# A change to a kernel

A Trainium2 kernel in raw Bass. Each change is traced through the code before it is run; then its result is given, and at the end why.

## The inputs

From the reference program:

~~~python
kernel_name = 'mk_conv_seq_d4_conv_nchw256_r2_3ae6a3'
~~~

The reference program's inputs, by name, type and shape:

~~~text
x: float32 [4, 128, 96, 96]
L0_conv_mag_w: float32 [128, 128]
L0_conv_mag_b: float32 [128]
L0_conv_phase_w: float32 [256, 256]
L0_conv_phase_b: float32 [256]
L0_conv_mag_gamma: float32 [128]
L0_conv_mag_beta: float32 [128]
L0_conv_mag_mean: float32 [128]
L0_conv_mag_var: float32 [128]
L0_conv_phase_gamma: float32 [256]
L0_conv_phase_beta: float32 [256]
L0_conv_phase_mean: float32 [256]
L0_conv_phase_var: float32 [256]
L0_conv_alpha: float32 [1]
L1_conv_cv1_w: float32 [64, 128]
L1_conv_cv1_b: float32 [64]
L1_conv_scale_w: float32 [1, 64, 1, 1]
L1_conv_in_proj_w: float32 [128, 64]
L1_conv_conv_w: float32 [64, 1, 3, 3]
L1_conv_conv_b: float32 [64]
L1_conv_x_proj_w: float32 [4, 10, 64]
L1_conv_dt_w: float32 [4, 64, 8]
L1_conv_dt_b: float32 [4, 64]
L1_conv_A_logs: float32 [256, 1]
L1_conv_Ds: float32 [256]
L1_conv_ln_g: float32 [64]
L1_conv_ln_b: float32 [64]
L1_conv_out_proj_w: float32 [64, 64]
L1_conv_cv2_w: float32 [128, 64]
L1_conv_cv2_b: float32 [128]
L2_conv_cpe1_w: float32 [128, 1, 3, 3]
L2_conv_cpe1_b: float32 [128]
L2_conv_n1_g: float32 [128]
L2_conv_n1_b: float32 [128]
L2_conv_inproj_w: float32 [128, 128]
L2_conv_inproj_b: float32 [128]
L2_conv_actproj_w: float32 [128, 128]
L2_conv_actproj_b: float32 [128]
L2_conv_dwc_w: float32 [128, 1, 3, 3]
L2_conv_dwc_b: float32 [128]
L2_conv_qk_w: float32 [128, 256]
L2_conv_qk_b: float32 [256]
L2_conv_lepe_w: float32 [128, 1, 3, 3]
L2_conv_lepe_b: float32 [128]
L2_conv_outproj_w: float32 [128, 128]
L2_conv_outproj_b: float32 [128]
L2_conv_cpe2_w: float32 [128, 1, 3, 3]
L2_conv_cpe2_b: float32 [128]
L2_conv_n2_g: float32 [128]
L2_conv_n2_b: float32 [128]
L2_conv_fc1_w: float32 [128, 512]
L2_conv_fc1_b: float32 [512]
L2_conv_fc2_w: float32 [512, 128]
L2_conv_fc2_b: float32 [128]
L3_conv_weight: float32 [128, 128, 3, 3]
~~~

## The kernel

This version passes the check below. Parts that the changes do not touch are left out, as marked.

~~~python
from contextlib import ExitStack
import numpy as np
import concourse.bass as bass
from concourse import mybir
F32 = mybir.dt.float32
BF16 = mybir.dt.bfloat16
ACT = mybir.ActivationFunctionType
ALU = mybir.AluOpType
ds = bass.ds
P = 128
CM = 64
ROWS = 8
HALF = ROWS // 2
BANK = 512
CREDIT = 3
HEADS = 8
RANK = 8
EPS = 1e-5
TAPS = [(0, 0), (0, -1), (0, 1), (-1, 0), (1, 0), (-1, -1), (-1, 1), (1, -1), (1, 1)]
TERM_TAPS = (1, 2)
VECTOR_TAPS = (3, 4, 5, 6)
CHAIN = 1 + len(TERM_TAPS) + len(VECTOR_TAPS)
# ... lines 23 to 29 stand in the diff
    return 3 * (tap[0] + 1) + tap[1] + 1
def pipelined(eng, count, stages):
    deepest = max(lag for lag, _ in stages)
    def step(t, parity, whole):
        for lag, stage in stages:
            if whole or 0 <= t - lag < count:
                stage(t - lag, (parity - lag) % 2)
    start = min(deepest + 1, count)
    pairs = (count - 1 - start) // 2
    for t in range(start):
        step(t, t % 2, False)
    if pairs >= 2:
        with eng.Fori(0, pairs, 1) as k:
            for u in range(2):
                step(2 * k + (start + u), (start + u) % 2, True)
        start += 2 * pairs
    for t in range(start, count + deepest):
        step(t, t % 2, False)
def build(nc, t, out):
    B, _, S, _ = t["x"].shape
    NB = S // ROWS
    N = S * S
    BLK = ROWS * S
    HC = HALF * S
    SP = S + 2
# ... lines 55 to 60 stand in the diff
        return i * (NB * each) + (b * each + step)
    def landed(i, b, p):
        return i * (8 * NB) + (b * 8 + (16 - 8 * p))
    ctx = ExitStack()
    with ctx:
        def sb(name, shape, dt=F32):
            return ctx.enter_context(nc.sbuf_tensor(name, shape, dt))
        def sem(name):
            return ctx.enter_context(nc.semaphore(name))
        psum = ctx.enter_context(nc.psum_tensor("psum", [P, 8, BANK], F32))
        def pair(bank):
            return psum[:, bank:bank + 2, 0:HC]
        def rows_of(ap):
            return ap.rearrange("p a (r w) -> p a r w", w=S)
        R = [sb(f"region{k}", [P, REGION]) for k in range(4)]
        def padded(k):
            return R[k][:, 0:SP * SP].rearrange("p (h w) -> p h w", w=SP)
        def flat(k, b):
# ... lines 79 to 86 stand in the diff
            return R[k][:, n * BLK:(n + 1) * BLK]
        def halves(ap):
            return ap.rearrange("p (a c) -> p a c", a=2)
        def by_rows(ap):
            return ap.rearrange("p (a r w) -> p a r w", a=2, w=S)
        names = {}
        def mat(name, cols=P, rows=P, dt=F32):
            names[name] = sb("m_" + name, [rows, cols], dt)
            return names[name]
# ... lines 96 to 103 left out
        same_half = mat("same_half")
        dwl1 = mat("dwl1")
        w_dt = [mat(f"w_dt{n}") for n in range(2)]
        w_B = [mat(f"w_B{n}") for n in range(2)]
        w_C = [mat(f"w_C{n}") for n in range(2)]
# ... lines 109 to 115 stand in the diff
        kv, kv_rot, kmean = mat("kv"), mat("kv_rot"), mat("kmean")
        fc1 = mat("fc1", 4 * P)
# ... lines 118 to 127 stand in the diff
            width += groups[name] if name in groups else 1
        host_width = at[CHIP_COLS[0]]
        cols = sb("cols", [P, width])
        def col(name, n=0, rows=slice(0, P)):
            return cols[rows, at[name] + n:at[name] + n + 1]
        def tap_weight(conv, tap):
            return col("taps", 9 * convs.index(conv) + tap_column(tap))
        def chain_tap(eng, i, conv, n, k, tile_of):
            def stage(b, p):
                tgt = by_row(tile_of(p))
                eng.wait_ge(tap_done[n - 1], tapped(i, conv, b))
                eng.scalar_tensor_tensor(out=tgt, in0=prow(k, b, *TAPS[n]), scalar=tap_weight(conv, TAPS[n]), in1=tgt,
                                         op0=ALU.mult, op1=ALU.add).then_inc(tap_done[n], 1)
            return stage
        def chain_tile(conv, n, p):
            return region_tile(0, 2 * n + p) if conv == "cpe2" else tile((0, 4, 6)[n] + p)
        block_signals = []
        def signal(name, owner):
            s = sem(name)
            block_signals.append((s, owner))
            return s
        setup_loaded = sem("setup_loaded")
        late_loaded = sem("late_loaded")
        setup_vec = sem("setup_vec")
        setup_act = sem("setup_act")
        setup_pe = sem("setup_pe")
        ready = sem("ready")
        x_in = [sem(f"x_in{n}") for n in range(2)]
# ... lines 156 to 191 left out
        e2_v = signal("e2_v", "a")
# ... lines 193 to 203 left out
        f1_tab = [sem(f"f1_tab{n}") for n in range(2)]
        image_begun = sem("image_begun")
        kv_pe = sem("kv_pe")
        kv_vec = sem("kv_vec")
# ... lines 208 to 211 left out
        f2_qc = signal("f2_qc", "g")
        f2_qs = signal("f2_qs", "g")
        f2_den = signal("f2_den", "p")
        f2_log = signal("f2_log", "a")
# ... lines 216 to 221 stand in the diff
        f2_ta = signal("f2_ta", "g")
# ... lines 223 to 228 stand in the diff
        g_x3 = signal("g_x3", "v")
        g_tap7 = signal("g_tap7", "v")
        g_t = signal("g_t", "v")
        g_yc = signal("g_yc", "p")
# ... lines 233 to 240 left out
        h_store = [sem(f"h_store{n}") for n in range(2)]
        borders = sem("borders")
        term_done = {n: sem(f"term_done{n}") for n in TERM_TAPS}
        tap_done = [sem(f"tap_done{n}") for n in range(CHAIN)]
        l0_steps = sem("l0_steps")
        l0_join = sem("l0_join")
        setup_steps = sem("setup_steps")
        def credit(eng, owner):
            for s, o in block_signals:
                if o == owner:
                    eng.sem_inc(s, CREDIT * (4 if s is g_fc1 or s is g_gelu else 1))
            for n, s in enumerate(tap_done):
                if owner == ("a" if n == 0 else "g" if n in TERM_TAPS else "v"):
                    eng.sem_inc(s, CREDIT)
        def all_done(eng, i, *signals):
            eng.wait_ge(ready, 1)
            for s in signals:
                k = 4 if s is g_fc1 or s is g_gelu else 1
                eng.wait_ge(s, i * (NB * k) + (NB + CREDIT) * k)
# ... lines 260 to 271 left out
        w3_nat = R[2][:, 0:9 * P]
        w3_T = R[2][:, 9 * P:18 * P]
        raw_in = R[3][:, 128:256]
        raw_act = R[3][:, 256:384]
        raw_fc1 = R[3][:, 384:896]
# ... lines 277 to 283 stand in the diff
            (cv1, t["cv1_w"]), (opj2[:, 0:64], t["out_proj"]), (opj2[:, 64:128], t["out_proj"]), (cv2T, t["cv2T"]),
            (raw_in, t["inproj_w"]), (raw_act, t["actproj_w"]), (raw_fc1, t["fc1_w"]),
            (fc2[:, :].rearrange("p (j o) -> p j o", j=4), t["fc2_w"].rearrange("(j p) o -> p j o", p=P)),
            (w_q[:, :], t["qk_w"][:, 0:P]), (w_k[:, :], t["qk_w"][:, P:2 * P]),
            (w_out[:, :], t["outproj_w"]), (kb_row, t["kb_row"]), (half_ones, t["c_half"]),
# ... lines 289 to 296 left out
        for sweep in range(2):
            for half in range(2):
                for what in range(2):
                    c0 = P * (2 * sweep + what) + CM * half
# ... lines 301 to 304 left out
        def by_row(ap):
            return ap.rearrange("p (r w) -> p r w", w=S)
        def is_first(b):
            return isinstance(b, int) and b == 0
# ... lines 309 to 319 left out
        def signs():
            return R[1][:, :].bitcast(BF16)[:, 0:SP * SP].rearrange("p (h w) -> p h w", w=SP)
        def pad_rows(k, b, parts, up=0):
            return padded(k)[parts, ds(ROWS * b + (1 - up), ROWS), 1:1 + S].rearrange("p (a r) w -> p a r w", a=2)
# ... lines 324 to 329 stand in the diff
        pair_sum = [R[2][:, (8 + 2 * p) * QUARTER:(10 + 2 * p) * QUARTER] for p in range(2)]
        quad_sum = [quarter(12 + p) for p in range(2)]
        low_pos = [quarter(14 + p) for p in range(2)]
        low_wide = [R[2][:, (16 + 2 * p) * QUARTER:(18 + 2 * p) * QUARTER] for p in range(2)]
        high = [R[2][:, 5 * BLK + p * 9 * S:5 * BLK + (p + 1) * 9 * S].rearrange("p (r w) -> p r w", w=S)
# ... lines 335 to 343 left out
        def _(sp):
            for dst, src in loads:
                sp.dma_start(dst, src).then_inc(setup_loaded, 16)
            sp.wait_ge(setup_vec, 1)
            for dst, src in late_loads:
                sp.dma_start(dst, src).then_inc(late_loaded, 16)
            for p in range(2):
                sp.sem_inc(h_store[p], 16)
            sp.wait_ge(ready, 1)
            with sp.Fori(0, B, 1) as i:
                def load_x(b, p):
                    sp.wait_ge(l0_high, done(i, b - 2))
                    sp.dma_start(x_tile[p], t["x"][ds(i, 1), :, ds(ROWS * b, ROWS), :]
                                 .rearrange("a c h w -> (a c) (h w)")).then_inc(x_in[p], 16)
                def load_tok_table(b, p):
                    sp.wait_ge(f1_kc, done(i, b - 2))
# ... lines 360 to 365 stand in the diff
                    sp.dma_start(R[3][:, 2 * p * BLK:(2 * p + 2) * BLK],
                                 t["tab_ch"][ds(b, 1), :, :].rearrange("a p n -> (a p) n")).then_inc(f2_tab[p], 16)
                def store(b, p):
                    sp.wait_ge(h_scale, done(i, b))
                    sp.dma_start(out[ds(i, 1), :, ds(ROWS * b, ROWS), :].rearrange("a c h w -> (a c) (h w)"),
                                 tile(p)).then_inc(h_store[p], 16)
# ... lines 372 to 380 stand in the diff
        @block.gpsimd
        def _(g):
            credit(g, "g")
            g.wait_ge(ready, 1)
            with g.Fori(0, B, 1) as i:
                def clear_frame(image, last=1):
# ... lines 387 to 389 left out
                    g.memset(image[:, 1:SP - last, SP - 1:SP], 0.0).then_inc(borders, 1)
                all_done(g, i - 1, *G_ALL)
                g.sem_inc(image_begun, 1)
                clear_frame(padded(3), last=2)
                def first_sum(b, p):
# ... lines 395 to 397 left out
                    g.tensor_tensor(tile(4 + p), tile(p), tile(2 + p), ALU.add).then_inc(b_taps[0], 1)
                pipelined(g, NB, [(1, first_sum)])
                for sweep in range(2):
# ... lines 401 to 406 left out
                    def add_y(b, p):
                        y = flat(3, sweep_block(sweep, b))
                        g.wait_ge(c["hc"], done(i, b))
                        g.tensor_tensor(y, y, tile(4 + p), ALU.add).then_inc(c["y"], 1)
# ... lines 411 to 414 left out
                def gate(b, p):
                    z = flat(1, b)[0:CM]
                    g.wait_ge(d_norm, done(i, b))
                    g.tensor_tensor(z, tile(2 + p)[0:CM], z, ALU.mult).then_inc(d_gate, 1)
                pipelined(g, NB, [(0, gate)])
                def add_term(conv, n):
                    def stage(b, p):
                        g.wait_ge(term_done[n], termed(i, conv, b))
                        g.wait_ge(tap_done[n - 1], tapped(i, conv, b))
                        g.tensor_tensor(chain_tile(conv, n, p), chain_tile(conv, n - 1, p), chain_tile(conv, n, p),
                                        ALU.add).then_inc(tap_done[n], 1)
                    return stage
                taps = [add_term("cpe1", tap) for tap in TERM_TAPS]
# ... lines 428 to 431 left out
                taps = [add_term("dwc", tap) for tap in TERM_TAPS]
                pipelined(g, NB, [(3, tap) for tap in taps])
                def ksum(b, p):
# ... lines 435 to 438 left out
                    else:
                        g.wait_ge(f1_ksum, done(i, b - 1))
                        g.tensor_tensor(tile(6), tile(6), tile(p), ALU.add).then_inc(f1_ksum, 1)
                pipelined(g, NB, [(3, ksum)])
                def turned(b, p):
                    g.wait_ge(f2_phi, done(i, b))
                    g.wait_ge(f2_tab[p], landed(i, b, p))
                    g.wait_ge(f2_num, done(i, b - 2))
                    g.tensor_tensor(region_tile(3, 4 + p), tile(p), region_tile(3, 2 * p), ALU.mult).then_inc(f2_qc, 1)
                    g.tensor_tensor(region_tile(3, 6 + p), tile(p), region_tile(3, 2 * p + 1), ALU.mult).then_inc(f2_qs, 1)
# ... lines 449 to 455 stand in the diff
                taps = [add_term("cpe2", tap) for tap in TERM_TAPS]
                pipelined(g, NB, [(0, tap) for tap in taps])
                all_done(g, i, g_t)
                clear_frame(signs())
                clear_frame(padded(0))
        @block.scalar
        def _(a):
# ... lines 463 to 472 left out
            with a.Fori(0, B, 1) as i:
# ... lines 474 to 482 left out
                def silu_z(b, p):
                    a.wait_ge(a_mm, done(i, b))
                    a.activation(pad_rows(3, b, slice(CM, P), up=1), rows_of(pair(3))[CM:P], ACT.Identity,
                                 bias=col("xc_b", rows=slice(CM, P)))
                    a.activation(halves(flat(1, b)), pair(5), ACT.Silu, bias=col("z_b")).then_inc(a_act, 1)
                a.wait_ge(borders, i * 5 + 1)
                pipelined(a, NB, [(3, silu_z), (0, relus)])
                def silu_u(b, p):
# ... lines 491 to 493 left out
                    a.activation(turned.rearrange("p (a r) w -> p a r w", a=2), rows_of(pair(2 * p))[CM:P], ACT.Silu,
                                 bias=col("l1_cb", rows=slice(CM, P))).then_inc(b_act, 1)
# ... lines 496 to 499 left out
                        a.activation(by_row(tile(2 * n + p)), prow(3, b, *scan_tap(n)), ACT.Copy, scale=col("l1taps", n))\
# ... lines 501 to 504 left out
                for sweep in range(2):
                    c = c_sets[sweep]
                    def soft(b, p):
# ... lines 508 to 516 left out
                        a.activation(halves(relu_tiles[:, BLK * p:BLK * (p + 1)]), pair(2 * p), ACT.Relu,
                                     bias=col(f"l1_dtb{sweep}")).then_inc(c["relu"], 1)
# ... lines 519 to 542 left out
                def first_tap(conv, k, tile_of, free):
                    def stage(b, p):
                        free(b)
                        a.activation(by_row(tile_of(p)), prow(k, b), ACT.Identity, scale=tap_weight(conv, TAPS[0]),
                                     bias=col(conv + "_b")).then_inc(tap_done[0], 1)
                    return stage
# ... lines 549 to 554 left out
                def term(conv, n, k, used):
                    def stage(b, p):
                        if n == TERM_TAPS[-1]:
                            a.wait_ge(used, done(i, b - 2))
                        else:
                            a.wait_ge(tap_done[n + 1], tapped(i, conv, b - 2))
                        a.activation(by_row(chain_tile(conv, n, p)), prow(k, b, *TAPS[n]), ACT.Copy,
                                     scale=tap_weight(conv, TAPS[n])).then_inc(term_done[n], 1)
                    return stage
                def squares(b, p):
                    a.wait_ge(e1["yc"], done(i, b))
                    a.wait_ge(e1["tn"], done(i, b - 2))
                    a.activation(halves(tile(2 + p)), pair(2 + 2 * p), ACT.Square).then_inc(e1["sq"], 1)
                def root(b, p):
                    a.wait_ge(e1["var"], done(i, b))
                    a.activation(halves(tile(2 + p)), pair(6), ACT.Ln, bias=col("eps")).then_inc(e1["log"], 1)
                    a.wait_ge(e1["log"], done(i, b))
                    a.activation(tile(2 + p), tile(2 + p), ACT.Exp, scale=-0.5).then_inc(e1["rstd"], 1)
# ... lines 573 to 575 left out
                def silu_act(b, p):
                    a.wait_ge(e2_mm, done(i, b))
                    a.activation(halves(flat(2, b)), pair(2), ACT.Silu, bias=col("act_o")).then_inc(e2_act, 1)
                def silu_v(b, p):
                    a.wait_ge(e2_sum, done(i, b))
                    a.activation(prow(0, b), by_row(tile(2 + p)), ACT.Silu).then_inc(e2_v, 1)
                a.wait_ge(borders, i * 5 + 3)
                pipelined(a, NB, terms("dwc", 3, 3, e2_ti, e2_sum) + [(5, silu_v), (0, silu_act)])
                def stage(b, p):
                    a.wait_ge(e2_v, done(i, b))
                    a.wait_ge(f1_mm, done(i, b - 2))
                    a.activation(by_row(region_tile(3, p)), prow(0, b), ACT.Copy).then_inc(f1_stage, 1)
# ... lines 588 to 596 left out
                def query_exp(b, p):
# ... lines 598 to 602 left out
                    a.activation(region_tile(3, 8 + p), region_tile(3, 8 + p), ACT.Exp, scale=-1.0).then_inc(f2_exp, 1)
                def reciprocal(b, p):
                    a.wait_ge(f2_den, done(i, b))
                    a.activation(halves(region_tile(3, 10 + p)), pair(2), ACT.Ln, bias=col("tiny")).then_inc(f2_log, 1)
                    a.wait_ge(f2_log, done(i, b))
# ... lines 608 to 615 stand in the diff
                    a.activation(halves(tile(2 + p)), pair(2), ACT.Square).then_inc(g_sq, 1)
                def g_root(b, p):
                    a.preload_act_table_set("natural_log_exp_and_others")
                    a.wait_ge(g_var, done(i, b))
                    a.activation(halves(tile(2 + p)), pair(6), ACT.Ln, bias=col("eps")).then_inc(g_log, 1)
                    a.wait_ge(g_log, done(i, b))
                    a.activation(tile(2 + p), tile(2 + p), ACT.Exp, scale=-0.5).then_inc(g_rstd, 1)
                def gelu(j):
                    def stage(b, p):
                        a.wait_ge(g_fc1, steps(i, b, 4, 4 * CREDIT + j + 1))
                        a.activation(halves(tile(4 + j)), pair(0), ACT.Gelu, bias=col("fc1_o", j)).then_inc(g_gelu, 1)
                    return stage
                def sign(b, p):
                    a.wait_ge(g_x3, done(i, b))
                    a.activation(signs()[:, ds(ROWS * b + 1, ROWS), 1:1 + S],
                                 flat(3, b).rearrange("p (r w) -> p r w", w=S), ACT.Sign).then_inc(g_sign, 1)
                all_done(a, i, f2_lepe, f2_sum)
                tap, first, second = terms("cpe2", 1, 0, f2_t2, g_t)
                pipelined(a, NB, [(4, gelu(0)), tap, (6, sign), (4, gelu(1)), first, second, (4, gelu(2)), (3, g_root),
                                  (4, gelu(3)), (2, g_squares)])
                def scale_out(b, p):
                    a.wait_ge(h_mm, done(i, b))
                    a.wait_ge(h_store[p], landed(i, b, p))
                    a.activation(halves(tile(p)), pair(2 * p), ACT.Copy, scale=col("w3_s")).then_inc(h_scale, 1)
                pipelined(a, NB, [(0, scale_out)])
        @block.tensor
        def _(pe):
# ... lines 643 to 658 left out
            for j in range(4):
                last = pe.matmul(psum[:, 3, 4 + j:5 + j], raw_fc1[:, P * j:P * (j + 1)], col("n2_b"), start=True, stop=True)
            last.then_inc(setup_pe, 1)
            pe.wait_ge(ready, 1)
            def product(bank, terms):
                for s in range(2):
                    for n, (weights, moving) in enumerate(terms):
                        last = pe.matmul(psum[:, bank + s, 0:HC], weights[:, :], moving(s),
                                         start=(n == 0), stop=(n == len(terms) - 1))
                return last
# ... lines 669 to 674 left out
            def taps(conv, k, b):
                return [(d, image_rows(k, b, *tap)) for d, tap in zip(diag[conv], TAPS[CHAIN:])]
            with pe.Fori(0, B, 1) as i:
# ... lines 678 to 729 left out
                    product(0, taps("cpe1", 0, b)).then_inc(e1["conv"], 1)
# ... lines 731 to 734 left out
                def var(b, p):
                    pe.wait_ge(e1["sq"], done(i, b))
                    pe.wait_ge(e1["log"], done(i, b - 1))
                    product(6, [(avg128, static(tile(2 + p)))]).then_inc(e1["var"], 1)
                all_done(pe, i, d_norm)
                pipelined(pe, NB, [(3, centre), (4, var), (1, convolve)])
                def in_act(b, p):
# ... lines 742 to 744 left out
                    product(2, [(w_act, flat_rows(2, b))]).then_inc(e2_mm, 1)
                def dwc(b, p):
                    pe.wait_ge(e2_ti, done(i, following(b)))
                    pe.wait_ge(e2_sum, done(i, b - 2))
                    product(4 + 2 * p, taps("dwc", 3, b)).then_inc(e2_conv, 1)
                all_done(pe, i, e1["tn"])
                pipelined(pe, NB, [(4, dwc), (0, in_act)])
                def keys(b, p):
# ... lines 753 to 756 left out
                    for n in range(NT):
                        tokens = region_tile(3, p)[:, P * n:P * (n + 1)]
                        pe.matmul(kin[:, n, 0:P], tokens, w_k[:, :], start=True, stop=True)
                        last = pe.transpose(kin[:, n, P:2 * P], tokens, ident[:, :])
                    last.then_inc(f1_mm, 1)
                def kv_sum(b, p):
# ... lines 763 to 765 left out
                    for n in range(NT):
                        first = isinstance(b, int) and b == 0 and n == 0
                        final = isinstance(b, int) and b == NB - 1 and n == NT - 1
                        last = pe.matmul(psum[:, 6, 0:2 * P], tile(4 + p)[:, P * n:P * (n + 1)], kcs(p)[:, n, :],
                                         start=first, stop=final)
                    last.then_inc(f1_kv, 1)
                all_done(pe, i, e2_act, e2_sum)
                pipelined(pe, NB, [(4, kv_sum), (1, keys)])
                acc = region_tile(3, 8)
# ... lines 775 to 779 left out
                for n in range(NT):
                    last = pe.matmul(psum[:, 6, 300:301], tile(6)[:, P * n:P * (n + 1)], col("one"),
                                     start=(n == 0), stop=(n == NT - 1))
                last.then_inc(kv_pe, 1)
                pe.wait_ge(kv_vec, i * 4 + 2)
                pe.matmul(psum[:, 0, 0:P], ident[:, :], turned[:, 0:P], start=True, stop=False)
                pe.matmul(psum[:, 0, 0:P], rotT[:, :], turned[:, P:2 * P], start=False, stop=True).then_inc(kv_pe, 1)
                pe.wait_ge(kv_vec, i * 4 + 3)
                pe.matmul(psum[:, 1, 0:P], rot[:, :], kv[:, :], start=True, stop=True).then_inc(kv_pe, 1)
                pe.wait_ge(kv_vec, i * 4 + 4)
                def query(b, p):
# ... lines 791 to 798 stand in the diff
                    pe.wait_ge(f2_log, done(i, b - 1))
                    product(2, [(kmean, static(tile(p)))]).then_inc(f2_den, 1)
                    pe.wait_ge(f2_qc, done(i, b))
                    pe.wait_ge(f2_qs, done(i, b))
# ... lines 803 to 805 left out
                def project(b, p):
# ... lines 807 to 809 left out
                    product(2, [(w_out, static(tile(2 + p)))]).then_inc(f2_out, 1)
                pipelined(pe, NB, [(2, attend), (4, project), (0, query), (1, convolve)])
                def g_centre(b, p):
                    pe.wait_ge(g_t, done(i, b))
                    pe.wait_ge(g_tn, done(i, b - 1))
                    product(2, [(cen128, flat_rows(3, b))]).then_inc(g_yc, 1)
                def g_variance(b, p):
                    pe.wait_ge(g_sq, done(i, b))
                    pe.wait_ge(g_log, done(i, b - 1))
                    product(6, [(avg128, static(tile(2 + p)))]).then_inc(g_var, 1)
                def up(j):
                    def stage(b, p):
                        if j == 0:
                            pe.wait_ge(g_tn, done(i, b))
                        pe.wait_ge(g_gelu, steps(i, b, 4, 4 * CREDIT + j))
                        product(0, [(fc1[:, P * j:P * (j + 1)], flat_rows(2, b))]).then_inc(g_fc1, 1)
                    return stage
                def down(j):
                    def stage(b, p):
                        if j == 0:
                            pe.wait_ge(g_x3, done(i, b - 1))
                        pe.wait_ge(g_gelu, steps(i, b, 4, 4 * CREDIT + j + 1))
                        for s in range(2):
                            last = pe.matmul(psum[:, 4 + s, 0:HC], fc2[:, P * j:P * (j + 1)], static(tile(4 + j))(s),
                                             start=(j == 0), stop=(j == 3))
                        if j == 3:
                            last.then_inc(g_fc2, 1)
# ... lines 837 to 839 left out
                def l3(b, p):
                    pe.wait_ge(g_sign, done(i, following(b)))
                    pe.wait_ge(h_scale, done(i, b - 2))
                    for s in range(2):
                        for n, (dh, dw) in enumerate(TAPS):
                            k = tap_column((dh, dw))
                            last = pe.matmul(psum[:, 2 * p + s, 0:HC], w3[:, P * k:P * (k + 1)],
                                             signs()[:, ds(ROWS * b + (1 + dh + HALF * s), HALF), 1 + dw:1 + dw + S],
                                             start=(n == 0), stop=(n == 8))
                    last.then_inc(h_mm, 1)
# ... lines 850 to 852 left out
        def _(v):
# ... lines 854 to 881 left out
            for n in range(2):
                v.tensor_scalar(col(f"l1_A{n}"), col(f"l1_A{n}"), -1.0, None, ALU.mult)
            v.tensor_scalar(col("w3_s"), col("w3_s"), 1.0 / (9 * P), None, ALU.mult)
            v.tensor_scalar(col("q_b1"), col("q_b"), 1.0, None, ALU.add)
            v.tensor_scalar(col("q_nb"), col("q_b"), -1.0, None, ALU.mult)
            for conv in ("cpe1", "cpe2"):
# ... lines 888 to 895 stand in the diff
            v.tensor_scalar(fc1[:, :], raw_fc1, col("n2_g"), None, ALU.mult)
            v.wait_ge(setup_pe, 1)
            v.tensor_copy(w_xc[:, :], psum[:, 0, 0:128])
            v.tensor_copy(w_z[:, :], psum[:, 0, 128:256])
            v.tensor_scalar(w_l1out[:, :], psum[:, 0, 256:384], col("l1_gb"), None, ALU.mult)
# ... lines 901 to 909 left out
            v.tensor_tensor(cols[:, at["fc1_o"]:at["fc1_o"] + 4], psum[:, 3, 4:8], cols[:, at["fc1_b"]:at["fc1_b"] + 4], ALU.add)
            link(v.memset(R[0][:, :], 0.0))
            v.sem_inc(ready, 1)
            with v.Fori(0, B, 1) as i:
                def split(b, p):
# ... lines 915 to 920 left out
                    v.tensor_tensor(pairs, xr[:, :, 0::2], xr[:, :, 1::2], ALU.add).then_inc(l0_steps, 1)
                    v.wait_ge(l0_steps, steps(i, b, 3, 1))
                    v.tensor_tensor(quads, pairs[:, 0::2, :], pairs[:, 1::2, :], ALU.add).then_inc(l0_steps, 1)
# ... lines 924 to 933 left out
                def join(b, p):
                    lows = low_pos[p].rearrange("p (r w) -> p r w", w=S // 2)
                    v.wait_ge(l0_relu, done(i, b))
                    v.scalar_tensor_tensor(out=low_pos[p], in0=low_neg[p], scalar=col("nalpha"), in1=low_pos[p],
                                           op0=ALU.mult, op1=ALU.add).then_inc(l0_join, 1)
                    v.scalar_tensor_tensor(out=hs_pos[p], in0=hs_neg[p], scalar=col("nalpha"), in1=hs_pos[p],
                                           op0=ALU.mult, op1=ALU.add).then_inc(l0_join, 1)
                    v.wait_ge(l0_join, steps(i, b, 3, 1))
                    v.tensor_copy(out_low.rearrange("p (r w e) -> p r w e", w=S // 2, e=2),
                                  lows.unsqueeze(3).broadcast_to((P, HALF, S // 2, 2))).then_inc(l0_join, 1)
# ... lines 944 to 953 left out
                def scan_tap_stage(n):
                    def stage(b, p):
                        sofar = by_row(tile(4 + p))
                        v.wait_ge(b_taps[n - 2], done(i, b))
                        if n == 4:
                            v.wait_ge(b_mm, done(i, b - 2))
                        v.scalar_tensor_tensor(out=by_row(tile(6 + p)) if n == 4 else sofar,
                                               in0=prow(3, b, *scan_tap(n)), scalar=col("l1taps", n), in1=sofar,
                                               op0=ALU.mult, op1=ALU.add).then_inc(b_taps[n - 1], 1)
# ... lines 963 to 989 left out
                def rows(b, p):
# ... lines 991 to 997 left out
                def residual(b, p):
                    v.wait_ge(d_mm, done(i, b))
                    for s in range(2):
                        x = prow(0, b, rows=HALF, skip=HALF * s)
                        last = v.scalar_tensor_tensor(out=x, in0=pair(6)[:, s].rearrange("p (r w) -> p r w", w=S),
# ... lines 1003 to 1006 left out
                def add_taps(b, p):
                    v.wait_ge(tap_done[-1], tapped(i, "cpe1", b))
                    v.wait_ge(e1["conv"], done(i, b))
                    v.tensor_tensor(prow(1, b).rearrange("p (a r) w -> p a r w", a=2), by_rows(chain_tile("cpe1", 2, p)),
                                    rows_of(pair(0)), ALU.add).then_inc(e1["t"], 1)
# ... lines 1012 to 1015 left out
                taps = [chain_tap(v, i, "cpe1", tap, 0, lambda p: chain_tile("cpe1", 2, p)) for tap in VECTOR_TAPS]
                pipelined(v, NB, [(5, normalise), (2, add_taps)] + [(1, tap) for tap in taps])
                def ti(b, p):
                    v.wait_ge(e2_mm, done(i, b))
                    v.tensor_scalar(prow(3, b).rearrange("p (a r) w -> p a r w", a=2), rows_of(pair(0)), col("in_o"),
                                    None, ALU.add).then_inc(e2_ti, 1)
                def add_taps(b, p):
                    v.wait_ge(tap_done[-1], tapped(i, "dwc", b))
                    v.wait_ge(e2_conv, done(i, b))
                    v.wait_ge(e2_v, done(i, b - 2))
                    v.tensor_tensor(halves(tile(2 + p)), halves(chain_tile("dwc", 2, p)), pair(4 + 2 * p), ALU.add)\
                        .then_inc(e2_sum, 1)
                taps = [chain_tap(v, i, "dwc", tap, 3, lambda p: chain_tile("dwc", 2, p)) for tap in VECTOR_TAPS]
                pipelined(v, NB, [(1, ti), (4, taps[0]), (5, add_taps), (4, taps[1]), (4, taps[2]), (4, taps[3])])
                def key_in(b, p):
# ... lines 1031 to 1034 left out
                    v.tensor_tensor(by_tile(tile(p)), token_psum(p)[:, :, 0:P],
                                    kbias[:, :].unsqueeze(1).broadcast_to((P, NT, P)), ALU.add).then_inc(f1_bias, 1)
                    v.wait_ge(f1_bias, done(i, b))
                    if is_first(b):
                        v.wait_ge(e2_v, done(i, NB - 1))
# ... lines 1040 to 1044 left out
                def key_turned(b, p):
# ... lines 1046 to 1048 left out
                    for which, given in enumerate((f1_kc, f1_ks)):
                        v.tensor_tensor(by_pairs(kcs(p)[:, :, P * which:P * (which + 1)]), by_pairs(by_tile(tile(p))),
                                        tok_table(p, which), ALU.mult).then_inc(given, 1)
# ... lines 1052 to 1054 left out
                v.wait_ge(kv_pe, i * 3 + 1)
                v.tensor_copy(region_tile(3, 9)[:, 0:2 * P], psum[:, 7, 0:2 * P])
                v.tensor_scalar(kmean[:, :], headmask[:, :], psum[:, 6, 300:301], 1.0 / N, ALU.mult, ALU.mult)\
                    .then_inc(kv_vec, 1)
                v.wait_ge(kv_pe, i * 3 + 2)
                v.scalar_tensor_tensor(out=kv[:, :], in0=psum[:, 0, 0:P], scalar=1.0 / N, in1=headmask[:, :],
                                       op0=ALU.mult, op1=ALU.mult).then_inc(kv_vec, 1)
# ... lines 1062 to 1071 stand in the diff
                    v.wait_ge(f2_qs, done(i, b - 2))
                    v.scalar_tensor_tensor(out=halves(tile(p)), in0=pair(0), scalar=col("q_b1"),
                                           in1=halves(region_tile(3, 8 + p)), op0=ALU.add, op1=ALU.max).then_inc(f2_phi, 1)
                def attention(b, p):
                    v.wait_ge(f2_num, done(i, b))
# ... lines 1077 to 1079 left out
                        .then_inc(f2_nz, 1)
                def residual2(b, p):
                    v.wait_ge(f2_out, done(i, b))
                    for s in range(2):
                        x = prow(1, b, rows=HALF, skip=HALF * s)
# ... lines 1085 to 1093 stand in the diff
                    v.scalar_tensor_tensor(out=acc, in0=prow(1, b, *TAPS[7]), scalar=tap_weight("cpe2", TAPS[7]), in1=acc,
                                           op0=ALU.mult, op1=ALU.add).then_inc(g_tap7, 1)
                def tap_8(b, p):
                    v.wait_ge(g_tap7, done(i, b))
                    v.scalar_tensor_tensor(out=by_row(flat(3, b)), in0=prow(1, b, *TAPS[8]),
                                           scalar=tap_weight("cpe2", TAPS[8]), in1=by_row(chain_tile("cpe2", 2, p)),
                                           op0=ALU.mult, op1=ALU.add).then_inc(g_t, 1)
                def g_normalise(b, p):
                    v.wait_ge(g_rstd, done(i, b))
                    v.tensor_tensor(halves(flat(2, b)), halves(tile(2 + p)), pair(2), ALU.mult).then_inc(g_tn, 1)
                def x3(b, p):
                    v.wait_ge(g_fc2, done(i, b))
                    v.scalar_tensor_tensor(out=halves(flat(3, b)), in0=pair(4), scalar=col("fc2_b"),
                                           in1=halves(flat(3, b)), op0=ALU.add, op1=ALU.add).then_inc(g_x3, 1)
                taps = [chain_tap(v, i, "cpe2", tap, 1, lambda p: chain_tile("cpe2", 2, p)) for tap in VECTOR_TAPS]
                pipelined(v, NB, [(1, taps[0]), (1, taps[1]), (5, x3), (1, taps[2]), (1, taps[3]), (1, tap_7), (1, tap_8),
                                  (3, g_normalise)])
def constants(S):
# ... lines 1112 to 1114 left out
    same_half = (c % CM == d % CM).astype(f)
    cen64 = same_half - f(1 / CM)
    rot = np.zeros((P, P), f)
    rot[0::2, 1::2][np.arange(P // 2), np.arange(P // 2)] = -1
    rot[1::2, 0::2][np.arange(P // 2), np.arange(P // 2)] = 1
    half = np.zeros((2, P), f)
# ... lines 1121 to 1127 stand in the diff
    ang = np.concatenate([np.broadcast_to(at[:, None, :], (S, S, k)), np.broadcast_to(at[None, :, :], (S, S, k))], -1)
    nb, blk = S // ROWS, ROWS * S
    ang = ang.reshape(nb, blk, 2 * k)
    cs = np.stack([np.cos(ang), np.sin(ang)]).astype(f)
    tok = cs.reshape(2, nb, blk // P, P, 2 * k).transpose(1, 3, 0, 2, 4).reshape(nb, P, blk)
# ... lines 1133 to 1135 left out
def layout(x):
# ... lines 1137 to 1139 left out
    l2 = {k[8:]: v for k, v in g.items() if k.startswith("L2_conv_")}
# ... lines 1141 to 1147 left out
    for name in ("inproj_w", "actproj_w", "fc1_w", "fc2_w", "qk_w", "outproj_w"):
        a[name] = l2[name]
    a["kb_row"] = l2["qk_b"][None, P:]
    a["w3_nat"] = w3.reshape(P, 9 * P)
# ... lines 1152 to 1157 stand in the diff
        "mag_var": l0["mag_var"], "ph_b": l0["phase_b"][:P], "ph_gamma": l0["phase_gamma"][:P],
        "ph_beta": l0["phase_beta"][:P], "ph_mean": l0["phase_mean"][:P], "ph_var": l0["phase_var"][:P],
        "alpha": np.repeat(l0["alpha"], P), "l1_dtb0": l1["dt_b"][:2].ravel(), "l1_dtb1": l1["dt_b"][2:].ravel(),
        "l1_A0": A[:2].ravel(), "l1_A1": A[2:].ravel(), "l1_gb": np.concatenate([l1["ln_g"], l1["ln_b"]]),
        "l1_scale": twice(l1["scale_w"].ravel()), "l1_cb": twice(l1["conv_b"]), "l1_cv1b": twice(l1["cv1_b"]),
        "cv2_b": l1["cv2_b"], "cpe1_b": l2["cpe1_b"], "n1_g": l2["n1_g"], "n1_b": l2["n1_b"], "in_b": l2["inproj_b"],
        "act_b": l2["actproj_b"], "dwc_b": l2["dwc_b"], "q_b": l2["qk_b"][:P], "lepe_b": l2["lepe_b"],
        "out_b": l2["outproj_b"], "cpe2_b": l2["cpe2_b"], "n2_g": l2["n2_g"], "n2_b": l2["n2_b"], "fc2_b": l2["fc2_b"],
        "fc1_b": l2["fc1_b"].reshape(4, P).T,
        "taps": np.concatenate([l2[c + "_w"].reshape(P, 9) for c in ("cpe1", "dwc", "lepe", "cpe2")], axis=1),
# ... lines 1168 to 1173 stand in the diff
def kernel(**inputs):
    import concourse.bacc as bacc
    from concourse.bass_utils import run_bass_kernel_spmd
    arrays = layout(inputs)
# ... lines 1178 to 1184 left out
~~~

## The check

Each version is built for the chip and then run in the instruction-level simulator with its race detector on. The run must end, and the outputs must be finite and agree with the reference within bounds. A version can fail by a data race, a semaphore race, a deadlock, NaN or inf, wrong values, a read of memory that it has not written, or a refusal by the build. The simulator fills memory that was never written with NaN and refuses most reads of bytes that still belong to an earlier tile.

## Change 1, to the kernel above

~~~diff
--- before.py
+++ after.py
@@ -23,7 +23,7 @@
 HOST_COLS = ["mag_b", "mag_gamma", "mag_beta", "mag_mean", "mag_var", "ph_b", "ph_gamma", "ph_beta", "ph_mean", "ph_var",
              "alpha", "l1_dtb0", "l1_dtb1", "l1_A0", "l1_A1", "l1_gb", "l1_scale", "l1_cb", "l1_cv1b", "cv2_b",
              "cpe1_b", "n1_g", "n1_b", "in_b", "act_b", "dwc_b", "q_b", "lepe_b", "out_b", "cpe2_b", "n2_g", "n2_b",
-             "fc2_b", "fc1_b", "taps", "l1taps", "l1_D"]
+             "fc2_b", "fc1_b", "taps", "l1taps", "l1_D", "reptaps"]
 CHIP_COLS = ["fc1_o", "mag_s", "mag_o", "mag_ns", "mag_no", "ph_s", "ph_o", "ph_ns", "ph_no", "nalpha", "xc_b", "z_b",
              "in_o", "act_o", "q_b1", "q_nb", "w3_s", "spare", "zero", "one", "eps", "tiny", "Dsum", "root", "root2"]
 def tap_column(tap):
@@ -55,6 +55,9 @@
     NT = BLK // P
     REGION = max(SP * SP, 25 * BLK // 2)
     QUARTER = BLK // 4
+    GROUP = HALF * SP
+    REP = 4 * GROUP
+    scratch = nc.dram_tensor("scratch", [P, SP * SP], F32).ap()
     def done(i, b):
         return i * NB + (b + (1 + CREDIT))
     def steps(i, b, each, step):
@@ -79,8 +82,8 @@
             return R[k][:, ds(BLK * b, BLK)]
         def prow(k, b, dh=0, dw=0, rows=ROWS, skip=0):
             return padded(k)[:, ds(ROWS * b + (1 + dh + skip), rows), 1 + dw:1 + dw + S]
-        work = sb("work", [P, 8 * BLK])
-        relu_tiles = sb("relu_tiles", [P, 2 * BLK])
+        work = sb("work", [P, 6 * BLK + 2 * REP])
+        relu_tiles = work[:, 8 * BLK:10 * BLK]
         def tile(n):
             return work[:, n * BLK:(n + 1) * BLK]
         def region_tile(k, n):
@@ -109,7 +112,9 @@
         cen64 = mat("cen64")
         w_l1out = mat("w_l1out")
         convs = ("cpe1", "dwc", "lepe", "cpe2")
-        diag = {c: [mat(f"{c}_{n}") for n in range(9 - CHAIN)] for c in convs}
+        diag = {c: [mat(f"{c}_{n}") for n in range(9 - CHAIN)] for c in convs if c != "lepe"}
+        shift_mask = mat("shift_mask", 32)
+        shifted = {"lepe": mat("lepe_shifted", 3 * P)}
         w_in, w_act, w_q, w_out = mat("w_in"), mat("w_act"), mat("w_q"), mat("w_out")
         w_k = mat("w_k")
         kbias = mat("kbias")
@@ -118,10 +123,10 @@
         fc2 = mat("fc2", 4 * P)
         w3 = mat("w3", 9 * P, dt=BF16)
         def tapped(i, conv, b):
-            return i * (4 * NB) + (b + (convs.index(conv) * NB + 1 + CREDIT))
+            return i * (3 * NB) + (b + (("cpe1", "dwc", "cpe2").index(conv) * NB + 1 + CREDIT))
         def termed(i, conv, b):
             return i * (3 * NB) + (b + (("cpe1", "dwc", "cpe2").index(conv) * NB + 1))
-        groups = {"fc1_b": 4, "taps": 36, "l1taps": 6, "l1_D": 4, "fc1_o": 4}
+        groups = {"fc1_b": 4, "taps": 36, "l1taps": 6, "l1_D": 4, "fc1_o": 4, "reptaps": 12}
         at, width = {}, 0
         for name in HOST_COLS + CHIP_COLS:
             at[name] = width
@@ -216,6 +221,9 @@
         f2_z = signal("f2_z", "a")
         f2_num = signal("f2_num", "p")
         f2_nz = signal("f2_nz", "v")
+        f2_centre = signal("f2_centre", "a")
+        f2_left = signal("f2_left", "v")
+        f2_right = signal("f2_right", "v")
         f2_conv = signal("f2_conv", "p")
         f2_lepe = signal("f2_lepe", "v")
         f2_sum = signal("f2_sum", "g")
@@ -223,6 +231,9 @@
         f2_out = signal("f2_out", "p")
         f2_t2 = signal("f2_t2", "v")
         f2_tab = [sem(f"f2_tab{n}") for n in range(2)]
+        v_stored = sem("v_stored")
+        f2_shift_begun = sem("f2_shift_begun")
+        v_shifted = [sem(f"v_shifted{n}") for n in range(2)]
         g_fc1 = signal("g_fc1", "p")
         g_gelu = signal("g_gelu", "a")
         g_fc2 = signal("g_fc2", "p")
@@ -277,7 +288,7 @@
         loads = [
             (ident[:, :], t["c_ident"]), (cen128[:, :], t["c_cen128"]), (avg128[:, :], t["c_avg128"]),
             (headmask[:, :], t["c_headmask"]), (rot[:, :], t["c_rot"]), (rotT[:, :], t["c_rotT"]),
-            (cen64[:, :], t["c_cen64"]), (same_half[:, :], t["c_e2"]),
+            (cen64[:, :], t["c_cen64"]), (same_half[:, :], t["c_e2"]), (shift_mask[:, :], t["c_shift"]),
             (ph_a[:, :], t["ph_aT"]), (ph_b[:, :], t["ph_bT"]), (magT[:, :], t["magT"]),
             (rhs_l1[:, 0:64], t["inprojT"][:, 0:64]), (rhs_l1[:, 64:128], t["inprojT"][:, 0:64]),
             (rhs_l1[:, 128:192], t["inprojT"][:, 64:128]), (rhs_l1[:, 192:256], t["inprojT"][:, 64:128]),
@@ -324,6 +335,8 @@
         def token_psum(p):
             v = psum[:, 3 * p:3 * p + 3, :].rearrange("p a c -> p (a c)")[:, 0:NT * 2 * P]
             return v.rearrange("p (n c) -> p n c", c=2 * P)
+        def shifted_rows(p):
+            return work[:, 6 * BLK + p * REP:6 * BLK + (p + 1) * REP]
         def quarter(n):
             return R[2][:, n * QUARTER:(n + 1) * QUARTER]
         x_tile = [region_tile(2, p) for p in range(2)]
@@ -360,6 +373,20 @@
                     sp.wait_ge(f1_ks, done(i, b - 2))
                     sp.dma_start(region_tile(3, 6 + p), t["tab_tok"][ds(b, 1), :, :].rearrange("a p n -> (a p) n"))\
                         .then_inc(f1_tab[p], 16)
+                def store_v(b, p):
+                    rows = ds(ROWS * SP * b, (ROWS + 2 if isinstance(b, int) and b == NB - 1 else ROWS) * SP)
+                    if is_first(b):
+                        sp.wait_ge(e2_v, done(i, NB - 1))
+                    sp.dma_start(scratch[:, rows], R[0][:, rows]).then_inc(v_stored, 16)
+                def load_shifted(b, p):
+                    sp.wait_ge(f2_conv, done(i, b - 2))
+                    if is_first(b):
+                        sp.wait_ge(v_stored, i * (16 * NB) + 16 * NB)
+                        sp.wait_ge(kv_pe, i * 3 + 1)
+                    for q in range(4):
+                        rows = scratch[:, ds(ROWS * SP * b + 2 * SP * q, GROUP)]
+                        sp.dma_start(shifted_rows(p)[32 * q:32 * q + 32, :].rearrange("c (j x) -> c j x", j=4),
+                                     rows.rearrange("(j c) x -> c j x", j=4)).then_inc(v_shifted[p], 16)
                 def load_ch_table(b, p):
                     sp.wait_ge(f2_qc, done(i, b - 2))
                     sp.wait_ge(f2_qs, done(i, b - 2))
@@ -372,9 +399,9 @@
                 all_done(sp, i - 1, *G_ALL)
                 pipelined(sp, NB, [(0, load_x)])
                 sp.wait_ge(e2_v, done(i, NB - 3))
-                pipelined(sp, NB, [(0, load_tok_table)])
+                pipelined(sp, NB, [(0, load_tok_table), (0, store_v)])
                 all_done(sp, i, f1_kv)
-                pipelined(sp, NB, [(0, load_ch_table)])
+                pipelined(sp, NB, [(0, load_ch_table), (0, load_shifted)])
                 pipelined(sp, NB, [(0, store)])
             for p in range(2):
                 sp.wait_ge(h_store[p], 16 + B * NB // 2 * 16)
@@ -449,7 +476,7 @@
                 def ta(b, p):
                     g.wait_ge(f2_nz, done(i, b))
                     g.wait_ge(f2_lepe, done(i, b))
-                    g.tensor_tensor(tile(2 + p), tile(6 + p), tile(2 + p), ALU.add).then_inc(f2_sum, 1)
+                    g.tensor_tensor(tile(2 + p), tile(4 + p), tile(2 + p), ALU.add).then_inc(f2_sum, 1)
                     g.wait_ge(f2_sum, done(i, b))
                     g.tensor_tensor(tile(2 + p), tile(2 + p), flat(2, b), ALU.mult).then_inc(f2_ta, 1)
                 pipelined(g, NB, [(3, ta), (1, turned)])
@@ -608,8 +635,11 @@
                     a.activation(region_tile(3, 10 + p), region_tile(3, 10 + p), ACT.Exp, scale=-1.0).then_inc(f2_z, 1)
                 all_done(a, i, f1_kv)
                 a.preload_act_table_set("natural_log_exp_and_others")
-                tap = first_tap("lepe", 0, lambda p: tile(4 + p), lambda b: a.wait_ge(f2_lepe, done(i, b - 2)))
-                pipelined(a, NB, [(0, tap), (2, reciprocal), (0, query_exp)])
+                def lepe_centre(b, p):
+                    a.wait_ge(f2_sum, done(i, b - 2))
+                    a.activation(by_row(tile(4 + p)), prow(0, b), ACT.Identity, scale=tap_weight("lepe", TAPS[0]),
+                                 bias=col("lepe_b")).then_inc(f2_centre, 1)
+                pipelined(a, NB, [(0, lepe_centre), (2, reciprocal), (0, query_exp)])
                 def g_squares(b, p):
                     a.wait_ge(g_yc, done(i, b))
                     a.wait_ge(g_tn, done(i, b - 2))
@@ -791,8 +821,17 @@
                     pe.wait_ge(f2_phi, done(i, b - 1))
                     product(0, [(w_q, image_rows(0, b))]).then_inc(f2_q, 1)
                 def convolve(b, p):
+                    pe.wait_ge(v_shifted[p], i * (32 * NB) + (b * 32 + (64 - 32 * p)))
                     pe.wait_ge(f2_lepe, done(i, b - 1))
-                    product(6, taps("lepe", 0, b)).then_inc(f2_conv, 1)
+                    pe.sem_inc(f2_shift_begun, 1)
+                    rows = shifted_rows(p).rearrange("p (j r w) -> p j r w", j=4, w=SP)
+                    for dw in range(3):
+                        for j in range(4):
+                            for s in range(2):
+                                c0, half = P * dw + 32 * j, slice(CM * s, CM * s + CM)
+                                last = pe.matmul(psum[32 * j:32 * j + 32, 6 + s, 0:HC], shifted["lepe"][half, c0:c0 + 32],
+                                                 rows[half, j, :, dw:dw + S], start=(dw == 0), stop=(dw == 2))
+                    last.then_inc(f2_conv, 1)
                 def attend(b, p):
                     pe.wait_ge(f2_phi, done(i, b))
                     pe.wait_ge(f2_t2, done(i, b - 3))
@@ -888,8 +927,12 @@
                 v.tensor_scalar(tap_weight(conv, (0, 0)), tap_weight(conv, (0, 0)), 1.0, None, ALU.add)
             link(v.reduce_sum(col("Dsum"), cols[:, at["l1_D"]:at["l1_D"] + 4], mybir.AxisListType.X))
             for conv in convs:
+                if conv in shifted:
+                    continue
                 for d, tap in zip(diag[conv], TAPS[CHAIN:]):
                     v.tensor_scalar(d[:, :], ident[:, :], tap_weight(conv, tap), None, ALU.mult)
+            for n in range(12):
+                v.tensor_scalar(shifted["lepe"][:, 32 * n:32 * n + 32], shift_mask[:, :], col("reptaps", n), None, ALU.mult)
             v.tensor_scalar(dwl1[:, :], same_half[:, :], col("l1taps", 5), None, ALU.mult)
             v.tensor_scalar(w_in[:, :], raw_in, col("n1_g"), None, ALU.mult)
             v.tensor_scalar(w_act[:, :], raw_act, col("n1_g"), None, ALU.mult)
@@ -1062,10 +1105,16 @@
                 v.wait_ge(kv_pe, i * 3 + 3)
                 v.tensor_copy(kv_rot[:, :], psum[:, 1, 0:P]).then_inc(kv_vec, 1)
                 def add_taps(b, p):
-                    v.wait_ge(tap_done[-1], tapped(i, "lepe", b))
+                    v.wait_ge(f2_right, done(i, b))
                     v.wait_ge(f2_conv, done(i, b))
-                    v.wait_ge(f2_sum, done(i, b - 2))
-                    v.tensor_tensor(halves(tile(6 + p)), halves(tile(4 + p)), pair(6), ALU.add).then_inc(f2_lepe, 1)
+                    v.tensor_tensor(halves(tile(4 + p)), halves(tile(4 + p)), pair(6), ALU.add).then_inc(f2_lepe, 1)
+                def lepe_side(n, before, after):
+                    def stage(b, p):
+                        acc = by_row(tile(4 + p))
+                        v.wait_ge(before, done(i, b))
+                        v.scalar_tensor_tensor(out=acc, in0=prow(0, b, *TAPS[n]), scalar=tap_weight("lepe", TAPS[n]),
+                                               in1=acc, op0=ALU.mult, op1=ALU.add).then_inc(after, 1)
+                    return stage
                 def query_phi(b, p):
                     v.wait_ge(f2_exp, done(i, b))
                     v.wait_ge(f2_den, done(i, b - 2))
@@ -1085,9 +1134,8 @@
                         last = v.scalar_tensor_tensor(out=x, in0=pair(2)[:, s].rearrange("p (r w) -> p r w", w=S),
                                                       scalar=col("out_b"), in1=x, op0=ALU.add, op1=ALU.add)
                     last.then_inc(f2_t2, 1)
-                taps = [chain_tap(v, i, "lepe", tap, 0, lambda p: tile(4 + p)) for tap in TERM_TAPS + VECTOR_TAPS]
-                pipelined(v, NB, [(2, add_taps), (1, taps[0]), (1, query_phi), (1, taps[1]), (1, taps[2]), (1, taps[3]),
-                                  (4, residual2), (1, taps[4]), (2, attention), (1, taps[5])])
+                left, right = lepe_side(1, f2_centre, f2_left), lepe_side(2, f2_left, f2_right)
+                pipelined(v, NB, [(2, add_taps), (1, left), (1, query_phi), (1, right), (4, residual2), (2, attention)])
                 def tap_7(b, p):
                     acc = by_row(chain_tile("cpe2", 2, p))
                     v.wait_ge(tap_done[-1], tapped(i, "cpe2", b))
@@ -1121,7 +1169,8 @@
     half[0, :CM], half[1, CM:] = 1, 1
     out = {"c_ident": eye, "c_cen128": eye - f(1 / P), "c_avg128": np.full((P, P), 1 / P, f),
            "c_headmask": (c // (P // HEADS) == d // (P // HEADS)).astype(f), "c_rot": rot, "c_rotT": rot.T.copy(),
-           "c_cen64": cen64, "c_e2": same_half, "c_half": half}
+           "c_cen64": cen64, "c_e2": same_half, "c_half": half,
+           "c_shift": (np.arange(P)[:, None] % 32 == np.arange(32)[None, :]).astype(f)}
     k = P // 4
     theta = f(1) / (f(10000.0) ** (np.arange(k, dtype=f) / f(k))).astype(f)
     at = (np.arange(S, dtype=f)[:, None] * theta).astype(f)
@@ -1152,6 +1201,9 @@
     a["w3_T"] = w3.transpose(1, 2, 3, 0).reshape(P, 9 * P)
     def twice(v):
         return np.concatenate([v, v])
+    def shifted_taps(w):
+        w = w.reshape(4, 32, 3, 3)[:, :, 0::2, :].transpose(2, 1, 3, 0).reshape(CM, 12)
+        return twice(w)
     A, Ds, cw = l1["A_logs"].reshape(4, CM), l1["Ds"].reshape(4, CM), l1["conv_w"].reshape(CM, 9)
     columns = {
         "mag_b": l0["mag_b"], "mag_gamma": l0["mag_gamma"], "mag_beta": l0["mag_beta"], "mag_mean": l0["mag_mean"],
@@ -1168,6 +1220,7 @@
         "l1taps": np.concatenate([np.concatenate([cw[:, 0:3], cw[:, 3:6]]),
                                   np.concatenate([cw[:, 6:9], np.zeros((CM, 3), cw.dtype)])], axis=1),
         "l1_D": twice(Ds.T),
+        "reptaps": shifted_taps(l2["lepe_w"]),
     }
     a["cols"] = np.concatenate([columns[n].reshape(P, -1) for n in HOST_COLS], axis=1)
     return {k: np.ascontiguousarray(v) for k, v in a.items()}
~~~

### Trace

1. The diff, hunk by hunk.
- HOST_COLS gains "reptaps" (12 columns), filled by `shifted_taps`.
- GROUP, REP and the DRAM tensor `scratch` are new.
- `work` becomes 6*BLK + 2*REP, and `relu_tiles` becomes a view of it.
- The lepe diagonals go; `shift_mask` and `lepe_shifted` come.
- `tapped` counts three convs instead of four.
- New signals: f2_centre, f2_left, f2_right. New semaphores: v_stored, f2_shift_begun, v_shifted[2].
- SP gains `store_v` and `load_shifted`.
- GpSimd `ta` reads tile(4+p) instead of tile(6+p).
- ACT gets `lepe_centre` in place of `first_tap`, waiting on f2_sum instead of f2_lepe.
- PE `convolve` becomes 24 small matmuls into banks 6 and 7.
- Vector gets `lepe_side` twice, and `add_taps` works in place on tile(4+p).

2. Space. 2*REP = 32*(S+2) = 32S + 64, and 4*BLK = 32S, so `work` grows 64 floats over the old work plus relu_tiles. Diagonals give back 1024 B; new matrices and columns take 128 + 1536 + 48 B. Net growth is 944 B per partition. The total cannot be formed from the printed lines. `relu_tiles` ends at 10*BLK, inside the new width.

3. Do the weights line up? `shifted_taps` gives row kh*32 + c and column 4*kw + j, repeated on the upper 64 partitions. Partition group q loads padded rows 8b+2q to 8b+2q+3. For s=0, q=0 is dh=-1 and q=1 is dh=+1 of output rows 8b to 8b+3; for s=1, q=2 and q=3 are the same for rows 8b+4 to 8b+7. The column start 128*dw + 32*j is block 4*dw + j. With centre, left and right elsewhere, all nine taps are present once, and `lepe_b` enters in the centre.

4. PSUM. Each (j, s) pair owns quadrant j of bank 6+s, and `start=(dw == 0)` clears only that bank and quadrant, as the Trainium skill's PSUM page describes. Row tile 0 always writes bank 6 and row tile 64 always bank 7, so two row tiles never share a bank here. Operands start at partitions 0 or 64 and outputs at 32j, which the tensor-engine page allows.

5. Scratch bounds. The last store covers rows 8(NB-1) to S+1 because `isinstance(b, int) and b == NB - 1` holds: `pipelined` with depth 0 and even NB leaves its last trip static. The last load, q=3, ends at (8(NB-1)+6+4)*SP = SP*SP. Every frame element is stored before `sp.wait_ge(v_stored, i * (16 * NB) + 16 * NB)` passes, which is the complete count.

6. v_shifted arithmetic. Four DMAs of 16 give 64 per block. b=0,p=0: 64; b=1,p=1: 32+32 = 64; b=2,p=0: 128; per image 32*NB. The next load into a slot waits `f2_conv` of b-2, after PE's wait on that slot, so no two batches share a semaphore in flight.

7. Overlap of shifted_rows with tiles 6 and 7. The earlier dwc users end at e2_sum, which PE awaits; the tile(6) read by PE precedes `kv_pe` i*3+1, and `load_shifted` at b=0 waits for that. Gelu writes tiles 6 and 7 only after `all_done(a, i, f2_lepe, f2_sum)`, behind the last convolve. The overlap holds.

8. tap_done counts. lepe no longer increments any of the seven, cpe2 moves to index 2, and each image now adds 3*NB. Consistent.

9. Do SP and PE block each other? `convolve(b)` runs at PE step b+1 and needs `load_shifted(b)`, which follows `load_ch_table(b)`, needing f2_qc and f2_qs of b-2. `turned(b-2)` is GpSimd step b-1, after `ta(b-4)`. Those need PE steps up to b-2. No cycle comes from this part alone.

10. ACT in the same phase. The list is `[(0, lepe_centre), (2, reciprocal), (0, query_exp)]`, and `step` runs stages in list order. Thus ACT step t issues lepe_centre(t), then reciprocal(t-2), then query_exp(t). The new wait is `a.wait_ge(f2_sum, done(i, b - 2))`. Can f2_sum(b-2) be reached by then?
 - ACT step 0: lepe_centre(0) waits done(0,-2) = 2; the credit of 3 covers it. query_exp(0) follows.
 - ACT step 1: done(0,-1) = 3, covered. query_exp(1) follows.
 - ACT step 2: lepe_centre(2) waits done(0,0) = 4, so a real increment from `ta(0)` is needed.

11. Following f2_sum(0). `ta(0)` waits `g.wait_ge(f2_nz, done(i, b))` and f2_lepe(0). f2_nz(0) comes from Vector `attention(0)`, which waits f2_num(0) and then lines 1077 to 1079, left out. PE's part of attend(0) can proceed: its `f2_log` wait is for b-1, so den(0) and num(0) are available. What does `attention` use? `reciprocal` computes exp(-ln(den)) into region_tile(3, 10+p) and increments f2_z. f2_nz is the normalised numerator that `ta` adds to the local convolution, and no printed line consumes f2_z or that tile. `ta` itself uses only tiles 2+p, 4+p and flat(2), so the division must have been applied before it, in `attention`. The hidden wait line cannot be quoted, but the data dependence is forced by the printed stages on either side.

12. So f2_nz(0) needs f2_z(0), made by reciprocal(0). That is at ACT step 2, behind lepe_centre(2). The Trainium skill says the ScalarE queue is strict FIFO, so the blocked activation holds reciprocal(0) back. The cycle is lepe_centre(2) → f2_sum(0) → ta(0) → f2_nz(0) → attention(0) → f2_z(0) → reciprocal(0) → lepe_centre(2).

13. Would the removed wait have closed a cycle too? The old `first_tap` waited f2_lepe(b-2), which needs only taps and convolve, not the reciprocal; and the old f2_sum wait sat on Vector `add_taps`, reaching back four steps. Moving f2_sum to ACT, because `ta` now reads tile(4+p), is what creates the loop. Credits cover only b=0 and 1, and the stage order is fixed, so no schedule avoids it.

14. Weighing. Layout, bounds, PSUM and the DMA counts trace clean; the total space and semaphore total are not visible. The certain fault on every schedule is the wait cycle in the first image at ACT step 2 of the query phase. The forecast is a hang there, before any output is stored; the remaining doubt is the three unseen lines of `attention`.

Verdict before the run: it deadlocks (chance of passing: 5 in 100).

### Result

The version deadlocked.

~~~text
DeadlockException: Deadlock detected!
simulate(): machine quiescent with 16 timeline(s) still parked — deadlock:
  Core 0: PL waits for DVE, DVE waits for ACT, ACT waits for PL.
  The program has branches, so an instruction said to be still to come may never run.
  Core 0: PL is stuck at I-941 (EventSemaphore, just before kernel.py:479): f2_nz (Sem201) is 3 and must be >= 4. DVE I-7919 (TensorTensor, kernel.py:1128) would add 1, but comes 1 instruction after I-7918, where DVE is stuck; 7 more instructions would add to it.
  Core 0: DVE is stuck at I-7918 (EventSemaphore, just before kernel.py:1128): f2_z (Sem199) is 3 and must be >= 4. ACT I-2447 (Activation, kernel.py:635) would add 1, but comes 2 instructions after I-2443, where ACT is stuck; 5 more instructions would add to it.
  Core 0: ACT is stuck at I-2443 (Activation, kernel.py:640): f2_sum (Sem207) is 3 and must be >= 4. PL I-942 (TensorTensor, kernel.py:479) would add 1, but comes 1 instruction after I-941, whe
~~~

## Trying a fix

Steps 10 to 12 of the trace found this cycle. The message puts PL at f2_nz, DVE at f2_z and ACT at f2_sum, each 3 where 4 is needed: three credits, with done(i, 0) wanted. I-2447 is the increment of `reciprocal` behind the blocked `lepe_centre`. The end is cut.

~~~diff
--- before.py
+++ after.py
@@ -640,5 +640,5 @@
                     a.activation(by_row(tile(4 + p)), prow(0, b), ACT.Identity, scale=tap_weight("lepe", TAPS[0]),
                                  bias=col("lepe_b")).then_inc(f2_centre, 1)
-                pipelined(a, NB, [(0, lepe_centre), (2, reciprocal), (0, query_exp)])
+                pipelined(a, NB, [(2, reciprocal), (0, lepe_centre), (0, query_exp)])
                 def g_squares(b, p):
                     a.wait_ge(g_yc, done(i, b))
~~~

ACT step t now issues reciprocal(t-2) before lepe_centre(t), so attention(t-2) and ta(t-2) can finish while lepe_centre(t) waits. Their printed PE, DVE and PL predecessors need nothing later from ACT. The f2_sum guard on tile(4 + p) stays, and no count or space changes. The remaining risk is a left-out wait, or a race or wrong value that the early hang hid; the printed shift layout and DMA counts agree. Chance of passing: 82 in 100.

The patched version passed the check.

The pass confirms that the wait cycle is gone once `reciprocal` leads the list, and it shows no second fault; the patched version was not run on a chip. The patch cures the fault with one reordered line and keeps the whole change. It gives up no printed guard, but `query_exp(t)` still queues behind the f2_sum wait of `lepe_centre(t)`. Putting `lepe_centre` last in the list is another place to mend.

## Why change 1 failed

The rule is the code's semaphore counts plus in-order issue on each engine: a wait must not depend on an increment queued behind it on the same engine.

Before the change the printed waits kept to it. The centre tap waited f2_lepe of b-2, and Vector's `add_taps` for that block waited f2_sum of b-4. The reciprocal behind that sum, `reciprocal(b-4)`, was issued at ACT step b-2, two steps before the tap.

A chip would hang too: the Trainium skill calls ScalarE, VectorE and GpSimd queues strict FIFO, and an unsatisfiable set of waits hangs. Not run on a chip.

The trace in hindsight. Steps 10 to 12 decided it. Step 13 is false where it says the old wait on f2_lepe "needs only taps and convolve": the old `add_taps` also waited f2_sum of b-2. The other numbers recount, including 944 B and the v_shifted values 64, 64 and 128. Step 11 inferred the f2_z wait from left-out lines; the message confirms it. The patched version, which keeps the layout, settles the open doubts on space and semaphore total.

To carry over. When a change moves a buffer-reuse wait to another engine, list that engine's stages in issue order at the first step past the credits. Check whether the awaited signal depends on a stage queued later on the same engine.
